# A change to a kernel

A Trainium2 kernel in Tile. Each change is traced through the code before it is run; then its result is given, and at the end why.

## The kernel

This version passes the check below. Parts that the changes do not touch are left out, as marked.

~~~python
from contextlib import ExitStack
import numpy as np
import concourse.bass as bass
import concourse.tile as tile
from concourse import mybir
from concourse._compat import with_exitstack
F32 = mybir.dt.float32
F16 = mybir.dt.float16
F32R = mybir.dt.float32r
BF = mybir.dt.bfloat16
I32 = mybir.dt.int32
AF = mybir.ActivationFunctionType
# ... lines 13 to 15 left out
PSUM = bass.MemoryType.PSUM
DRAM = bass.MemoryType.DRAM
W = 32
J = 3
EG = 128 * J
SG = 4
B = 8
F = 64
H = 4
D = H * F
C_EA, C_H, XW = 5, 69, 134
BIG = float(2.0 ** 100)
# ... lines 28 to 31 left out
DW = 12
DT_ = 10
# ... lines 34 to 38 left out
def plan(N, E):
    NB = N // 128 + 1
    NG = -(-E // EG)
    lo, hi = [], []
    for g in range(NG):
        nom = (g * EG * N) // E
        lo.append(max(0, min(nom - SLACK, NB * 128 - W)))
        hi.append(max(0, min(nom + SLACK, NB * 128 - W)))
    return NB, NG, lo, hi
def plan1(N, E):
    NB, NG, _, _ = plan(N, E)
    ng = min(NG, -(-int(NG * (1 - DENSE)) // SG) * SG)
    e0 = ng * EG
    nb = max(0, -(-(E - e0) // DE))
    lo, hi = [], []
    for k in range(nb):
        nom = ((e0 + k * DE) * N) // E
        lo.append(max(0, min(nom - SLACK, NB * 128)))
        hi.append(max(0, min(nom + SLACK, NB * 128)))
    return ng, nb, lo, hi
@with_exitstack
def gnn_kernel(ctx, tc, N, E, x_in, src_in, dst_in, dstp_in, dstn_in, base_in, lohi_in, srcd_in, dstd_in, strd_in, strp_in, based_in,
               lohid_in, iota_in, ea_in, cst_in, wcat_in, wec_in, wl2_in,
               wr_in, brow_in, attz_in, attrow_in, bout_in, gb_in, w1_in, b1_in, out):
    nc = tc.nc
    NB, NG, LO, HI = plan(N, E)
    NG1, ND, DLO, DHI = plan1(N, E)
    NTD = ND * DT_
    NDP = based_in.shape[1]
    NA = max(NB * DW, 128)
    NP = NB * 128
    NT = NG * J
    NGP = base_in.shape[1]
    SP = [ENG.SP]
    const = ctx.enter_context(tc.tile_pool(name="const", bufs=1))
# ... lines 74 to 82 stand in the diff
    TAB = [dram.tile([NP, H * 65], F32, name=f"TAB{i}") for i in range(2)]
    LAB = [dram.tile([NP, 69], F32, name=f"LAB{i}") for i in range(2)]
    SAB = [dram.tile([NP, F], F32, name=f"SAB{i}") for i in range(2)]
    SDB = [dram.tile([NP + 128, F], F32, name=f"SDB{i}") for i in range(2)]
    DT = dram.tile([NT, 128], BF, name="DT")
    FT = dram.tile([2, NT, 128], BF, name="FT")
    cst = const.tile([128, 547], F32, name="cst")
    nc.sync.dma_start(cst[:], cst_in)
    ident = cst[:, 0:128]
    nrow = cst[:, 128:129]
    nmask = cst[:, 129:130]
    iota = cst[:, 130:162]
    lowtri = cst[:, 290:418]
    identb = const.tile([128, 128], BF, name="identb")
    nc.vector.tensor_copy(identb[:], ident[:])
    ones = const.tile([128, 128], F32, name="ones")
    nc.vector.memset(ones[:], 1.0)
    onesb = const.tile([96, 128], BF, name="onesb")
    nc.vector.memset(onesb[:], 1.0)
    srcs = res.tile([128, NT], I32, name="srcs")
    nc.sync.dma_start(srcs[:], src_in)
    base_i = res.tile([1, NGP], I32, name="base_i")
    delta = res.tile([128, NG, J], BF, name="delta")
    last = res.tile([128, NG, J], BF, name="last")
    wcat = const.tile([128, D], F32, name="wcat")
    nc.scalar.dma_start(wcat[:], wcat_in)
    wl2 = const.tile([128, 2, F], F32, name="wl2")
    nc.scalar.dma_start(wl2[:], wl2_in)
    wr = const.tile([66, D], F32, name="wr")
# ... lines 112 to 119 stand in the diff
    nc.scalar.dma_start(b1b[:], b1_in.partition_broadcast(128))
    gbb = const.tile([128, 2, F], F32, name="gbb")
    nc.scalar.dma_start(gbb[:], gb_in.partition_broadcast(128))
    tmp = ctx.enter_context(ExitStack())
    tp = tmp.enter_context(tc.tile_pool(name="tmp", bufs=1))
    wec = tp.tile([128, D], F32, name="wec")
    nc.scalar.dma_start(wec[:], wec_in)
    whi = const.tile([128, D], F32R, name="whi")
    nc.vector.tensor_copy(whi[:], wec[:])
    wlo = const.tile([128, D], F32R, name="wlo")
    nc.vector.tensor_tensor(wlo[:], wec[:], whi[:], ALU.subtract)
    boutb = tp.tile([128, 5, F], F32, name="boutb")
    nc.scalar.dma_start(boutb[:], bout_in.partition_broadcast(128))
    browb = tp.tile([128, 2, D], F32, name="browb")
    nc.scalar.dma_start(browb[:], brow_in.partition_broadcast(128))
    bself = tp.tile([128, D], F32, name="bself")
    nc.vector.tensor_tensor(bself[:], browb[:, 0], browb[:, 1], ALU.add)
    def parts(row, n, name):
        p = const.tile([96, n], BF, name=name)
# ... lines 139 to 141 left out
        for q in range(3):
            nc.vector.tensor_copy(p[32 * q:32 * q + 1, :], r[:])
            if q < 2:
                nc.vector.tensor_tensor(r[:], r[:], p[32 * q:32 * q + 1, :], ALU.subtract)
        return p
    bparts = parts(bself[0:1], D, "bparts")
    wself = const.tile([128, D], F32, name="wself")
    nc.vector.tensor_copy(wself[64:128], wcat[64:128])
    nc.vector.tensor_tensor(wself[0:64], wcat[0:64], wr[0:64], ALU.add)
    bout = tp.tile([128, F], F32, name="bout")
    nc.vector.tensor_reduce(bout[:], boutb[:, 0:4].rearrange("p h f -> p f h"), AX.X, ALU.add)
    nc.vector.scalar_tensor_tensor(bout[:], bout[:], 0.25, boutb[:, 4], ALU.mult, ALU.add)
    boutp = parts(bout[0:1], F, "boutp")
    tmp.close()
    zero = const.tile([128, H * 65], F32, name="zero")
    nc.vector.memset(zero[:], 0.0)
    h0 = res.tile([128, NB, F], F32, name="h0")
    out0 = res.tile([128, NB, F], F32, name="out0")
    rdeg = res.tile([128, NB], F32, name="rdeg")
    h1 = h0
    if ND:
        based_i = res.tile([1, NDP], I32, name="based_i")
        dval = res.tile([128, NTD], F32, name="dval")
        dpos = res.tile([128, NTD], F32, name="dpos")
        dplc = res.tile([DT_ * DW, ND], F32, name="dplc")
    flag = res.tile([1, 2], I32, name="flag")
# ... lines 168 to 175 stand in the diff
        lohi = pre.tile([1, 2, NGP], F32, name="lohi")
        nc.sync.dma_start(lohi[:], lohi_in)
        di = pre.tile([128, NT], I32, name="di")
        nc.sync.dma_start(di[:], dst_in)
        bf = pre.tile([1, NGP], F32, name="bf")
        nc.vector.tensor_copy(bf[:], bi[:])
        nc.vector.tensor_tensor(bf[:], bf[:], lohi[:, 0], ALU.max)
        nc.vector.tensor_tensor(bf[:], bf[:], lohi[:, 1], ALU.min)
        nc.vector.tensor_copy(base_i[:], bf[:])
        df = pre.tile([128, NG, J], F32, name="df")
        nc.vector.tensor_copy(df.rearrange("p g j -> p (g j)"), di[:])
        for c in range(0, NG, 512):
            n = min(512, NG - c)
            pb = bank(psm, "misc")
            nc.tensor.matmul(pb[:, :n], ones[0:1, :], bf[:, c:c + n], start=True, stop=True)
            for j in range(J):
                nc.vector.tensor_tensor(df[:, c:c + n, j], df[:, c:c + n, j], pb[:, :n], ALU.subtract)
# ... lines 193 to 201 left out
        nc.vector.tensor_tensor(dq_[:], di[:], dn[:], ALU.subtract)
        nc.vector.tensor_scalar(ff[:, 0], dq_[:], -BIG, None, ALU.mult)
        ok = pre.tile([128, NT], F32, name="ok")
        nc.vector.tensor_scalar(ok[:], dq_[:], 0.0, None, ALU.is_lt, op1=ALU.add, accum_out=cnt[:])
        pc = bank(psm, "misc")
# ... lines 207 to 210 left out
        nc.vector.tensor_tensor(dq_[:], dn2[:], di[:], ALU.subtract)
        nc.vector.tensor_scalar(ff[:, 1], dq_[:], -BIG, None, ALU.mult)
        nc.vector.tensor_scalar(last.rearrange("p g j -> p (g j)"), dq_[:], 1.0, None, ALU.min)
        for c in range(0, NT, 128):
            n = min(128, NT - c)
            pt = bank(psm, "misc", BF)
            for k, v in enumerate((db, ff[:, 0], ff[:, 1])):
                nc.tensor.transpose(pt[:n, 128 * k:128 * (k + 1)], v[:, c:c + n], identb[:])
            dts = pre.tile([128, 3, 128], BF, name="dts", bufs=3)
            nc.scalar.copy(dts[:n].rearrange("p k c -> p (k c)"), pt[:n, :384])
# ... lines 221 to 224 left out
        pc = bank(psm, "misc")
        nc.tensor.matmul(pc[0:1, 0:1], cnt[:], ones[:, 0:1], start=True, stop=True)
        nc.vector.tensor_scalar(bad[:, 0:1], pc[0:1, 0:1], float(NG * EG), None, ALU.is_lt)
        nc.vector.tensor_tensor(bad[:, 0:1], bad[:, 0:1], bad[:, 2:3], ALU.add)
        if NG > 2:
            dd = pre.tile([1, NGP], F32, name="dd")
            nc.vector.tensor_tensor(dd[:, :NG - 2], bf[:, 2:NG], bf[:, :NG - 2], ALU.subtract)
            nc.vector.tensor_scalar(dd[:, :NG - 2], dd[:, :NG - 2], float(W), None, ALU.is_lt, op1=ALU.add,
                                    accum_out=bad[:, 1:2])
            nc.vector.tensor_tensor(bad[:, 0:1], bad[:, 0:1], bad[:, 1:2], ALU.add)
        if ND:
            def add_bad(v):
                nc.vector.tensor_tensor(bad[:, 0:1], bad[:, 0:1], v, ALU.add)
            def inside(v, n, m, top):
# ... lines 239 to 241 left out
                pc = bank(psm, "misc")
# ... lines 243 to 254 left out
            if ND > 2:
                db2 = pre.tile([1, NDP], F32, name="db2")
                nc.vector.tensor_tensor(db2[:, :ND - 2], bdf[:, 2:ND], bdf[:, :ND - 2], ALU.subtract)
                nc.vector.tensor_scalar(db2[:, :ND - 2], db2[:, :ND - 2], 128.0, None, ALU.is_lt, op1=ALU.add,
# ... lines 259 to 265 left out
            nc.sync.dma_start(tdi[:], strd_in.partition_broadcast(128))
# ... lines 267 to 277 left out
            nc.vector.tensor_tensor(d1[:], d1[:], d2[:], ALU.subtract)
            inside(d1[:], 128, NTD, DW)
            nc.vector.scalar_tensor_tensor(dval[:], dval[:], float(DW), d1[:], ALU.mult, ALU.add)
            pb = bank(psm, "misc")
            nc.tensor.matmul(pb[:DT_ * DW, :ND], ones[0:1, :DT_ * DW], bdf[:, :ND], start=True, stop=True)
            nc.vector.tensor_copy(dplc[:], tpi[:])
            nc.vector.tensor_tensor(dplc[:], dplc[:], pb[:DT_ * DW, :ND], ALU.subtract)
            nc.vector.tensor_scalar(dplc[:], dplc[:], cst[:DT_ * DW, 418:419], None, ALU.add)
# ... lines 286 to 290 left out
    def norm(wk, xv, hv, nb):
        s = wk.tile([128, nb], F32, name="ln_s")
        nc.vector.tensor_reduce(s[:], xv, AX.X, ALU.add)
        nc.vector.tensor_scalar(s[:], s[:], 1.0 / F, None, ALU.mult)
        xc = wk.tile([128, nb, F], F32, name="ln_xc")
        nc.vector.tensor_tensor(xc[:], xv, s[:].unsqueeze(2).to_broadcast([128, nb, F]), ALU.subtract)
# ... lines 297 to 299 left out
        nc.vector.tensor_reduce(v[:], sq[:], AX.X, ALU.add)
        nc.vector.tensor_scalar(v[:], v[:], 1.0 / F, LN_EPS, ALU.mult, ALU.add)
# ... lines 302 to 306 left out
    with tc.tile_pool(name="ln", bufs=2) as wk:
# ... lines 308 to 314 left out
    def bc(ap, n):
        a = [list(q) for q in ap.ap]
        return bass.AP(ap.tensor, ap.offset, [a[0], [0, n]] + a[1:])
    neu = zero[:]
    z69 = zero[:, :69]
    z64 = zero[:, :64]
    def init0(c, n):
        for i in range(2):
            nc.sync.dma_start(TAB[i].rearrange("(b p) w -> p b w", p=128)[:, c:c + n, :], bc(neu, n))
            nc.sync.dma_start(LAB[i].rearrange("(b p) w -> p b w", p=128)[:, c:c + n, :], bc(z69, n))
# ... lines 325 to 349 stand in the diff
        pass
    def att_load(wk, g, dtb, base):
        s = Group()
        s.g, s.gx, s.base, s.dtb = g, gx[:, g % RING], base, dtb
        s.xrw = wk.tile([96, D], BF, name="xrw", bufs=6)
        nc.sync.dma_start(s.xrw[:], XR[bass.ds(base, W)].rearrange("n q c -> q n c"))
        return s
    def att_hot(wk, pair):
        q, n = pair[0].g % SG, len(pair)
        oh = wk.tile([96, 2 * EG], BF, name="oh", bufs=3)
        nc.vector.tensor_scalar(oh[:, :n * EG], pair[0].dtb[:, q * EG:(q + n) * EG], nrow[:96], None, ALU.is_equal)
        for k, s in enumerate(pair):
            s.oh = oh[:, k * EG:(k + 1) * EG]
    def att_turn_x(wk, s):
        px = bank(ps, "xt")
        for j in range(J):
            turn(px[:, 128 * j:128 * (j + 1)], s.gx[:, j, C_EA:C_EA + 128], ident[:])
        s.xh = wk.tile([128, EG], F32R, name="xh", bufs=3)
        nc.scalar.copy(s.xh[:], px[:, :EG])
        s.xl = wk.tile([128, EG], F32R, name="xl", bufs=3)
        nc.vector.tensor_tensor(s.xl[:], px[:, :EG], s.xh[:], ALU.subtract)
    def att_lin(wk, s):
        py = psy.tile([128, 2, 512], F32, name="y", tag="y")
        for hf in range(2):
            nc.tensor.matmul(py[:, hf, :EG], s.xrw[:, 128 * hf:128 * (hf + 1)], s.oh, start=True, stop=False)
            for k, (w, x) in enumerate(((whi, s.xh), (wlo, s.xh), (whi, s.xl))):
                nc.tensor.matmul(py[:, hf, :EG], w[:, 128 * hf:128 * (hf + 1)], x[:], start=False, stop=(k == 2))
        t = wk.tile([128, 2, EG], F32, name="t", bufs=2)
        nc.scalar.mul(t[:], py[:, :, :EG], 0.2)
        s.lr = wk.tile([128, 2, EG], F32, name="lr", bufs=3)
        nc.vector.tensor_tensor(s.lr[:], py[:, :, :EG], t[:], ALU.max)
    def att_score(pair, S, k, end):
        for hf in range(2):
            for u in range(2):
# ... lines 384 to 396 stand in the diff
            turn(pm[:, 128 * j:128 * (j + 1)], t.m[:, 128 * j:128 * (j + 1)], ident[:])
        nk = (t.n + 1) // 2
        t.mt = wk.tile([128, J, 2, B // 2, H], F32, name="mt")
        nc.scalar.copy(t.mt.rearrange("p j u k h -> p (j u) h k")[:, :, :, :nk],
                       pm[:, :EG].rearrange("p (c h k) -> p c h k", h=H, k=16)[:, :, :, :nk])
    def soft_max_out(t):
        for u in range(min(2, t.n)):
            nk = (t.n - u + 1) // 2
            g = t.g0 + u
            for j in range(J):
                nc.vector.tensor_tensor(
# ... lines 408 to 419 stand in the diff
                       pe[:, :EG].rearrange("p (c k) -> p c k", k=16)[:, :, :nk])
    def att_weigh(wk, t, k):
        g, n = t.g0 + 2 * k, min(2, t.n - 2 * k)
        a = Group()
        a.g, a.n = g, n
        a.s0 = wk.tile([128, J, 2, W], F32, name="s0")
        nc.vector.tensor_tensor(a.s0[:, :, :n], iota.unsqueeze(1).unsqueeze(1).to_broadcast([128, J, n, W]),
                                delta[:, g:g + n, :].rearrange("p u j -> p j u").unsqueeze(3).to_broadcast([128, J, n, W]),
                                ALU.is_equal)
        if n == 1:
            nc.vector.memset(a.s0[:, :, 1], 0.0)
        a.wg = wk.tile([128, J * 2, H, W], F32, name="wg", bufs=2)
        nc.vector.tensor_tensor(a.wg[:], a.s0.rearrange("p j u n -> p (j u) n").unsqueeze(2).to_broadcast([128, J * 2, H, W]),
                                t.et[:, k].rearrange("p (c h) -> p c h", h=H).unsqueeze(3).to_broadcast([128, J * 2, H, W]),
                                ALU.mult)
        return a
    def att_sum(wk, a, sts):
        po = bank(ps, "o")
        for j in range(J):
            for u in range(a.n):
                nc.tensor.matmul(po[32 * u:32 * u + W, 130:199], a.s0[:, j, u], gx[:, (a.g + u) % RING, j, 0:C_H],
                                 start=(j == 0), stop=(j == J - 1))
        for u in range(a.n):
            for j in range(J):
                nc.tensor.matmul(po[:, 65 * u:65 * (u + 1)], a.wg[:, 2 * j + u].rearrange("p h n -> p (h n)"),
                                 gx[:, (a.g + u) % RING, j, C_H:XW], start=(j == 0), stop=(j == J - 1))
        o = wk.tile([128, 2, 65], F32, name="o", bufs=4)
        lo = wk.tile([64, C_H], F32, name="lo", bufs=4)
        nc.scalar.copy(o[:, :a.n].rearrange("p u c -> p (u c)"), po[:, :65 * a.n])
        nc.scalar.copy(lo[:32 * a.n], po[:32 * a.n, 130:199])
        for u in range(a.n):
            g = a.g + u
            nc.sync.dma_start(TAB[g % 2][bass.ds(sts[g].base, W)].rearrange("n (h c) -> h n c", h=H), o[:, u])
# ... lines 453 to 466 stand in the diff
        nc.vector.tensor_scalar(rdb, ls[:, 0:1], 1.0, None, ALU.max)
# ... lines 468 to 480 stand in the diff
            nc.tensor.matmul(py[:, c], wself[:, c], hxt[:], start=False, stop=True)
# ... lines 482 to 489 stand in the diff
        w = wk.tile([128, 3, H], F32, name="w", bufs=3)
        nc.vector.tensor_scalar(w[:, 0:2], G[:, :, :, 64], 0.5, -BIG, ALU.is_lt, ALU.mult)
        nc.vector.tensor_tensor(w[:, 0:2], w[:, 0:2], L[:, :, 0:4], ALU.add)
        nc.vector.tensor_copy(w[:, 2], pn[:, 0:H])
# ... lines 494 to 502 stand in the diff
        nc.vector.scalar_tensor_tensor(dn[:], wd[:, 0], SM_EPS, wd[:, 1], ALU.add, ALU.add)
        nc.vector.tensor_tensor(dn[:], dn[:], w[:, 2], ALU.add)
# ... lines 505 to 511 stand in the diff
        for i in range(2):
            gw = wk.tile([128, H, F], F32, name="gw")
            for h in range(H):
# ... lines 515 to 529 stand in the diff
        nc.scalar.copy(ob, po[:, :F])
    with tc.tile_pool(name="wk", bufs=2) as wk:
        xr_at, fin_at, ini_at = {}, {}, {}
        CI = 7
        NR = (NG + 1) // 2
        for b in range(NB):
            g = next((g for g in range(NG) if HI[g] + W > 128 * b), NG - 1)
            xr_at.setdefault(max(-1, g // 2 - 7), []).append(b)
            g = next((g for g in range(NG) if LO[g] >= 128 * (b + 1)), NG)
            fin_at.setdefault(min(NG - 1, g) // 2, []).append(b)
        for c in range(0, NB, CI):
            g = next((g for g in range(NG) if HI[g] + W > 128 * c), NG - 1)
            ini_at.setdefault(max(-1, g // 2 - 4), []).append((c, min(CI, NB - c)))
        dtbs, st, steps = {}, {}, []
# ... lines 544 to 546 left out
        fls = [wk.tile([128, 2, EG], BF, name=f"fl{k}", bufs=1) for k in range(2)]
# ... lines 548 to 551 left out
        def fetch(r):
            for g in pair(r):
                if g % SG == 0:
                    n = min(SG, NG - g)
                    dtb = dtbs[g // SG] = wk.tile([96, SG * EG], BF, name="dtb", bufs=3)
                    nc.sync.dma_start(dtb[:, :n * EG],
                                      DT[g * J:(g + n) * J].rearrange("t p -> (t p)").partition_broadcast(96))
                x = gx[:, g % RING]
                nc.sync.dma_start(x[:, :, C_EA:C_H], ea_in[g * EG:(g + 1) * EG].rearrange("(j p) f -> p j f", j=J))
# ... lines 561 to 564 left out
        def load(r):
            for g in pair(r):
# ... lines 567 to 569 left out
                                      skip_runtime_bounds_check_because="clamped to these bounds on the chip")
                st[g] = att_load(wk, g, dtbs[g // SG], base)
        def open_batch(g0):
            t = Group()
            t.g0, t.n = g0, min(B, NG - g0)
            t.fl = fls[g0 // B % 2]
            for u in range(min(2, t.n)):
                nk = (t.n - u + 1) // 2
                for h in range(H):
                    c = 64 * u + 16 * h
                    nc.sync.dma_start(t.fl[c:c + nk], FT[:, g0 * J:(g0 + t.n) * J].rearrange("q (g j) p -> g q (j p)", j=J)[u:t.n:2])
# ... lines 581 to 597 stand in the diff
                    pass
                steps.remove(k)
        for r in range(LEAD // 2):
            fetch(r)
        for c, n in ini_at[-1]:
            init0(c, n)
        for b in xr_at[-1]:
            for _ in xr_block(wk, b):
                pass
        for r in range(min(2, NR)):
            load(r)
# ... lines 609 to 618 stand in the diff
                    steps.append([(0, 0), xr_block(wk, b), ("xr", b)])
                fetch(i + LEAD // 2)
                if i + 2 < NR:
                    load(i + 2)
                now, nxt = pair(i), pair(i + 1)
                if len(now) > 0:
# ... lines 625 to 638 stand in the diff
                if len(now) > 1:
# ... lines 640 to 654 stand in the diff
                    for g in pair(a.g // 2):
                        del st[g]
                    for b in fin_at.get(a.g // 2, []):
                        sl = slice(128 * b, 128 * (b + 1))
                        steps.append([(0, 0), att_node(wk, h0[:, b, :], [TAB[k][sl] for k in range(2)],
                                                       [LAB[k][sl] for k in range(2)], out0[:, b, :], rdeg[:, b:b + 1]),
                                      ("node", b)])
                done, wait = done + wait, []
                if i + 2 < NR:
                    att_hot(wk, [st[g] for g in pair(i + 2)])
# ... lines 665 to 671 stand in the diff
        df = wk.tile([128, 1], F32, name="v_df")
        nc.vector.tensor_copy(df[:], dst)
        dw = wk.tile([128, 128], F32, name="v_dw")
        nc.vector.tensor_copy(dw[:], df[:].to_broadcast([128, 128]))
        pt = bank(psm, "misc")
        turn(pt[:, :128], dw[:], ident[:])
        eq = wk.tile([128, 128], F32, name="v_eq")
        nc.vector.tensor_scalar(eq[:], pt[:, :128], df[:], None, ALU.is_equal)
        tr = wk.tile([128, 128], F32, name="v_tr")
        nc.vector.tensor_tensor(tr[:], eq[:], lowtri, ALU.mult)
        rk = wk.tile([128, 1], F32, name="v_rk")
        nc.vector.tensor_reduce(rk[:], tr[:], AX.X, ALU.add)
        nc.vector.tensor_scalar(rk[:], rk[:], 1.0, float(1 << 21), ALU.min, ALU.mult)
        nc.vector.tensor_tensor(rk[:], rk[:], df[:], ALU.add)
        ri = wk.tile([128, 1], I32, name="v_ri")
        nc.vector.tensor_copy(ri[:], rk[:])
        return eq, ri
    def gather(out, table, idx):
        nc.gpsimd.indirect_dma_start(out=out, out_offset=None, in_=table[:],
                                     in_offset=bass.IndirectOffsetOnAxis(ap=idx, axis=0))
    def scatter(table, idx, src):
        nc.gpsimd.indirect_dma_start(out=table[:], out_offset=bass.IndirectOffsetOnAxis(ap=idx, axis=0),
                                     in_=src, in_offset=None, bounds_check=NP - 1, oob_is_err=False)
    def indices(wk, g):
        ix = wk.tile([128, 2, J], I32, name="v_ix")
        nc.sync.dma_start(ix[:, 0, :], src_in.rearrange("p (g j) -> p g j", j=J)[:, bass.ds(g, 1), :])
        nc.sync.dma_start(ix[:, 1, :], dst_in.rearrange("p (g j) -> p g j", j=J)[:, bass.ds(g, 1), :])
# ... lines 699 to 705 stand in the diff
        gather(hs[:, 0:F], TH, src)
        nc.vector.tensor_copy(hs[:, F:2 * F], ea[:, j, :])
        hd = wk.tile([128, F], F32, name="v_hd")
        gather(hd[:], TH, dst)
        st = wk.tile([128, H, 65], F32, name="v_st")
        gather(st.rearrange("p h c -> p (h c)"), TAB[0], dst)
        lt = wk.tile([128, 69], F32, name="v_lt")
        gather(lt[:], LAB[0], dst)
        pt = bank(psm, "misc")
        turn(pt[:, 0:128], hs[:], ident[:])
        turn(pt[:64, 128:256], hd[:], ident[:])
        xt = wk.tile([128, 128], F32, name="v_xt")
        nc.vector.tensor_copy(xt[:], pt[:, 0:128])
        ht = wk.tile([66, 128], F32, name="v_ht")
        nc.vector.memset(ht[:], 1.0)
        nc.vector.tensor_copy(ht[0:64, :], pt[:64, 128:256])
        py = bank(psm, "misc")
        nc.tensor.matmul(py[:, :D], xt[:], wcat[:], start=True, stop=False)
        nc.tensor.matmul(py[:, :D], ht[:], wr[:], start=False, stop=True)
        t = wk.tile([128, D], F32, name="v_t")
        nc.scalar.mul(t[:], py[:, :D], 0.2)
        nc.vector.tensor_tensor(t[:], py[:, :D], t[:], ALU.max)
        nc.vector.tensor_tensor(t[:], t[:], attb[:], ALU.mult)
        al = wk.tile([128, H], F32, name="v_al")
        nc.vector.tensor_reduce(al[:], t.rearrange("p (h f) -> p h f", h=H), AX.X, ALU.add)
        mk = wk.tile([128, 128], F32, name="v_mk")
        nc.vector.tensor_scalar(mk[:], eq[:], BIG, -BIG, ALU.mult, ALU.add)
        nm = wk.tile([128, H], F32, name="v_nm")
        for h in range(H):
            aw = wk.tile([128, 128], F32, name="v_aw")
            nc.vector.tensor_copy(aw[:], al[:, h:h + 1].to_broadcast([128, 128]))
            pa = bank(psm, "misc")
            turn(pa[:, :128], aw[:], ident[:])
            nc.vector.tensor_tensor(aw[:], pa[:, :128], mk[:], ALU.add)
            nc.vector.tensor_reduce(nm[:, h:h + 1], aw[:], AX.X, ALU.max)
        om = wk.tile([128, H], F32, name="v_om")
        nc.vector.tensor_scalar(om[:], st[:, :, 64], 0.5, -BIG, ALU.is_lt, ALU.mult)
        nc.vector.tensor_tensor(om[:], om[:], lt[:, 0:4], ALU.add)
        nc.vector.tensor_tensor(nm[:], nm[:], om[:], ALU.max)
        wo = wk.tile([128, 2, H], F32, name="v_wo")
        nc.vector.tensor_tensor(wo[:, 0, :], om[:], nm[:], ALU.subtract)
        nc.vector.tensor_tensor(wo[:, 1, :], al[:], nm[:], ALU.subtract)
        nc.scalar.activation(wo[:], wo[:], AF.Exp)
        r = wk.tile([128, H, 65], F32, name="v_r")
        nc.vector.tensor_tensor(r[:, :, 0:64], hs[:, 0:F].unsqueeze(1).to_broadcast([128, H, F]),
                                wo[:, 1, :].unsqueeze(2).to_broadcast([128, H, F]), ALU.mult)
        nc.vector.tensor_copy(r[:, :, 64], wo[:, 1, :])
        po = bank(psm, "misc")
        nc.tensor.matmul(po[:, :H * 65], eq[:], r.rearrange("p h c -> p (h c)"), start=True, stop=True)
        nc.vector.tensor_tensor(st[:], st[:], wo[:, 0, :].unsqueeze(2).to_broadcast([128, H, 65]),
                                ALU.mult)
        nc.vector.tensor_tensor(st[:], st[:], po[:, :H * 65].rearrange("p (h c) -> p h c", h=H),
                                ALU.add)
        nc.vector.tensor_copy(lt[:, 0:4], nm[:])
        pl = bank(psm, "misc")
        e1 = wk.tile([128, 65], F32, name="v_e1")
        nc.vector.memset(e1[:, 0:1], 1.0)
        nc.vector.tensor_copy(e1[:, 1:65], ea[:, j, :])
        nc.tensor.matmul(pl[:, :65], eq[:], e1[:], start=True, stop=True)
        nc.vector.tensor_tensor(lt[:, 4:69], lt[:, 4:69], pl[:, :65], ALU.add)
        scatter(TAB[0], ri[:], st.rearrange("p h c -> p (h c)"))
        scatter(LAB[0], ri[:], lt[:])
    n_g = nc.values_load(flag[0:1, 0:1], min_val=0, max_val=NG,
                         skip_runtime_bounds_check_because="0 or the number of groups")
# ... lines 770 to 775 stand in the diff
                nc.sync.dma_start(rows(LAB[i], b), z69)
        with tc.For_i(0, n_g, 1) as g:
            ix = indices(wk, g)
            ea = wk.tile([128, J, F], F32, name="v_ea")
# ... lines 780 to 786 stand in the diff
            ob = wk.tile([128, F], F32, name="v_ob")
            rb = wk.tile([128, 1], F32, name="v_rb")
            for _ in att_node(wk, hb[:], [rows(t, b) for t in TAB], [rows(t, b) for t in LAB], ob[:], rb[:]):
                pass
            nc.vector.tensor_copy(out0[:, bass.ds(b, 1), :], ob[:].unsqueeze(1))
            nc.vector.tensor_copy(rdeg[:, bass.ds(b, 1)], rb[:])
    late = ctx.enter_context(tc.tile_pool(name="late", bufs=1))
    xs = late.tile([128, NB, F], F32, name="xs")
    for c in range(0, NB, CH):
        nb = min(CH, NB - c)
# ... lines 797 to 800 left out
    with tc.tile_pool(name="io", bufs=1) as io:
        iof = io.tile([128, NA], F32, name="iof")
        nc.sync.dma_start(iof[:], iota_in.partition_broadcast(128))
        nc.vector.tensor_copy(iota16[:], iof[:])
    with tc.tile_pool(name="mid", bufs=1) as wk:
        nc.vector.tensor_scalar(out0[:, NB - 1, :], out0[:, NB - 1, :], nmask, None, ALU.mult)
        s = wk.tile([128, F], F32, name="bn_s")
        nc.vector.tensor_reduce(s[:], out0.rearrange("p b f -> p f b"), AX.X, ALU.add)
        pm = bank(psm, "misc")
# ... lines 810 to 812 left out
        nc.vector.tensor_tensor(out0[:], out0[:], mu[:].unsqueeze(1).to_broadcast([128, NB, F]), ALU.subtract)
# ... lines 814 to 817 left out
        nc.vector.tensor_reduce(v[:], sq.rearrange("p b f -> p f b"), AX.X, ALU.add)
        pv = bank(psm, "misc")
        nc.tensor.matmul(pv[:, :F], ones[:], v[:], start=True, stop=True)
        sd = wk.tile([128, F], F32, name="sd")
        nc.vector.tensor_scalar(sd[:], pv[:, :F], 1.0 / N, BN_EPS, ALU.mult, ALU.add)
# ... lines 823 to 825 left out
        with tc.tile_pool(name="midc", bufs=2) as wc:
            for c in range(0, NB, CH):
# ... lines 828 to 830 left out
                nc.vector.tensor_tensor(ov, ov, gbb[:, 1].unsqueeze(1).to_broadcast([128, nb, F]), ALU.add)
                xv = xs[:, c:c + nb, :]
                nc.vector.scalar_tensor_tensor(xv, ov, 0.0, xv, ALU.max, ALU.add)
# ... lines 834 to 836 left out
                nc.scalar.copy(row[:, :, 0, :], hv)
                nc.vector.tensor_tensor(row[:, :, 1, :], hv, row[:, :, 0, :], ALU.subtract)
                nc.sync.dma_start(TH1.rearrange("(b p) w -> p b w", p=128)[:, c:c + nb, :],
                                  out0[:, c:c + nb, :])
    psa = ctx.enter_context(tc.tile_pool(name="psa", bufs=5, space=PSUM))
    psd = ctx.enter_context(tc.tile_pool(name="psd", bufs=1, space=PSUM))
    def sage_group(wk, g, gy, base):
# ... lines 844 to 847 left out
        po = bank(psm, "misc")
        for j in range(J):
            for i in range(2):
                nc.tensor.matmul(po[0:32, 0:64], s0[:, j, :], gy[:, q, j, i, :],
                                 start=(j == 0 and i == 0), stop=(j == J - 1 and i == 1))
        o = wk.tile([32, F], F32, name="o1", bufs=4)
        nc.scalar.copy(o[:], po[0:32, 0:64])
# ... lines 855 to 857 left out
    def dense_tile(wk, t, at, k):
# ... lines 859 to 862 left out
        for c in range(3):
# ... lines 864 to 867 left out
            pa = bank(psa, "cnt")
            nc.tensor.matmul(pa[:, :n], ohp[:], oha[:, a0 * DW:a1 * DW], start=True, stop=True)
            eng = nc.vector.tensor_copy if c == 2 and t % 2 else nc.scalar.copy
            eng(at[:, a0:a1, k * DW:(k + 1) * DW], pa[:, :n].rearrange("p (a n) -> p a n", n=DW))
    def dense_sum(wk, k, at, base):
        M = DT_ * DW
        pd = bank(psd, "dsum")
        for a in range(NB):
            nc.tensor.matmul(pd[:M, :128], at[:, a, :], h16[:, a].rearrange("p t f -> p (t f)"),
                             start=(a == 0), stop=(a == NB - 1))
            if (a + 1) * DT_ // NB != a * DT_ // NB and a < NB - 1:
                yield
        ds = wk.tile([M, 128], F32, name="ds")
        nc.scalar.copy(ds[:], pd[:M, :128])
        pl = wk.tile([M, 128], F32, name="pl")
        nc.vector.tensor_scalar(pl[:], iota128[:M], dplc[:, k:k + 1], None, ALU.is_equal)
        po = bank(psm, "misc")
        for i in range(2):
            nc.tensor.matmul(po[:, :F], pl[:], ds[:, i * F:(i + 1) * F], start=(i == 0), stop=(i == 1))
        o = wk.tile([128, F], F32, name="od")
        nc.scalar.copy(o[:], po[:, :F])
        nc.sync.dma_start(SDB[k % 2][bass.ds(base, 128)], o[:])
    def sage_node(wk, hb, xb, rdb, sabs, ob):
        n = len(sabs)
        S = wk.tile([128, 4, F], F32, name="S")
        for i in range(n):
            nc.scalar.dma_start(S[:, i, :], sabs[i])
        for i in range(1, n):
            nc.vector.tensor_tensor(S[:, 0, :], S[:, 0, :], S[:, i, :], ALU.add)
        hx = wk.tile([128, 128], F32, name="hx1")
        nc.vector.tensor_scalar(hx[:, 0:64], S[:, 0, :], rdb, None, ALU.mult)
        nc.vector.tensor_copy(hx[:, 64:128], hb)
        pt = bank(psm, "misc")
        turn(pt[:, :128], hx[:], ident[:])
        hxt = wk.tile([128, 128], F32, name="hxt1")
        nc.scalar.copy(hxt[:], pt[:, :128])
        po = bank(psm, "misc")
        nc.tensor.matmul(po[:, :F], hxt[:], w1[:], start=True, stop=True)
        o = wk.tile([128, F], F32, name="of")
        nc.vector.tensor_tensor(o[:], po[:, :F], xb, ALU.add)
        nc.vector.tensor_tensor(o[:], o[:], b1b[:], ALU.add)
# ... lines 909 to 913 left out
    with tc.tile_pool(name="wk1", bufs=2) as wk:
        per = NTD / max(1, NG1)
        gys, at = {}, None
# ... lines 917 to 929 left out
        def step():
            if sums and next(sums[0], 1):
                sums.pop(0)
# ... lines 933 to 935 left out
        done = set()
        inited = [set(), set()]
        def init(tabs, which, top):
            end = NB + which
            for b in range(min(end, top)):
                if b not in inited[which]:
                    n = min(7, end - b)
                    for i in range(2):
                        nc.scalar.dma_start(tabs[i].rearrange("(b p) w -> p b w", p=128)[:, b:b + n, :], bc(z64, n))
                    inited[which].update(range(b, b + n))
        if ND:
            inited[1].update(range(DLO[0] // 128))
        for g in range(NG1 + 1):
# ... lines 949 to 955 left out
            while t < (NTD if g >= NG1 - 1 else min(NTD, int(per * (g + 1)))):
                if t % DT_ == 0:
                    at = wk.tile([128, NB, DT_ * DW], F16, name="at")
                    init(SDB, 1, (DHI[k] + 128 + 127) // 128)
                dense_tile(wk, t, at, t % DT_)
                t += 1
                step()
                if t % DT_ == 0:
                    base = nc.values_load(based_i[0:1, k:k + 1], engines=SP, min_val=DLO[k], max_val=DHI[k],
                                          skip_runtime_bounds_check_because="clamped to these bounds on the chip")
                    while sums:
                        step()
                    sums.append(dense_sum(wk, k, at, base))
                    k += 1
            while g == NG1 and sums:
                step()
            for b in range(NB):
                if b in done:
                    continue
                tabs, g1, k1 = touched(b)
                if g1 <= g - 1 and k1 <= k - 3 or g == NG1:
                    done.add(b)
                    sl = slice(128 * b, 128 * (b + 1))
                    sage_node(wk, h1[:, b, :], xs[:, b, :], rdeg[:, b:b + 1], [t_[sl] for t_ in tabs], out[sl, :])
    with tc.tile_pool(name="slow1", bufs=1) as wk:
        with tc.For_i(0, n_b, 1) as b:
            nc.sync.dma_start(rows(SAB[0], b), z64)
        with tc.For_i(0, n_g, 1) as g:
            ix = indices(wk, g)
            for j in range(J):
                eq, ri = same(wk, ix[:, 1, j:j + 1])
# ... lines 987 to 989 left out
                gather(hs.bitcast(F32).rearrange("p t w -> p (t w)"), TH1, ix[:, 0, j:j + 1])
                st = wk.tile([128, F], F32, name="v_s1")
                gather(st[:], SAB[0], ix[:, 1, j:j + 1])
                po = bank(psm, "misc")
                for i in range(2):
                    nc.tensor.matmul(po[:, :F], eh[:], hs[:, i, :], start=(i == 0), stop=(i == 1))
                nc.vector.tensor_tensor(st[:], st[:], po[:, :F], ALU.add)
                scatter(SAB[0], ri[:], st[:])
# ... lines 998 to 1007 left out
def layout(inputs):
    a = {k: np.ascontiguousarray(inputs[k]) for k in _INS}
    N, E = a["x"].shape[0], a["src"].shape[0]
    NB, NG, LO, HI = plan(N, E)
    NP, EP, NGP = NB * 128, NG * EG, -(-NG // SG) * SG
# ... lines 1013 to 1025 left out
    prev[::EG], nxt[EG - 1::EG] = -1, N + 1
# ... lines 1027 to 1029 left out
    base[0, :NG] = dst[::EG]
# ... lines 1031 to 1036 left out
    e0, n = NG1 * EG, ND * DE
# ... lines 1038 to 1043 left out
    r["strd"] = d1[::128].copy()
# ... lines 1045 to 1052 left out
    ea = np.zeros((EP, F), np.float32)
    ea[:E] = a["edge_attr_64"]
    r["ea"] = ea
# ... lines 1056 to 1072 left out
    for h in range(H):
        attz[64 * (h % 2):64 * (h % 2) + 64, h // 2, 15 + 16 * (h % 2)] = a["L0_gnn_att"][h]
    r["attz"] = attz
    r["attrow"] = a["L0_gnn_att"].reshape(D)
    r["bout"] = np.concatenate([a["L0_gnn_b_l"].reshape(H, F), a["L0_gnn_bias"][None]], 0)
# ... lines 1078 to 1081 left out
def kernel(**inputs):
# ... lines 1083 to 1089 left out
    for name, a in lay.items():
        arrays[f"in_{name}_dram"] = a
        args.append(nc.dram_tensor(f"in_{name}_dram", a.shape, _mybir.dt.from_np(a.dtype), kind="ExternalInput").ap())
    args.append(nc.dram_tensor("out_0_dram", (NP, F), F32, kind="ExternalOutput").ap())
# ... lines 1094 to 1097 left out
~~~

## The check

Each version is built for the chip and then run in the instruction-level simulator with its race detector on. The run must end, and the outputs must be finite and agree with the reference within bounds. A version can fail by a data race, a semaphore race, a deadlock, NaN or inf, wrong values, a read of memory that it has not written, or a refusal by the build. The simulator fills memory that was never written with NaN and refuses most reads of bytes that still belong to an earlier tile. Tile gives a tile its slot at its first write; tiles of one tag take their slots in the order in which the code first writes them, while other ready work may be reordered; a deadlock over slots is found when the kernel is built.

## Change 1, to the kernel above

~~~diff
--- before.py
+++ after.py
@@ -74,9 +74,6 @@
     res = ctx.enter_context(tc.tile_pool(name="res", bufs=1))
     dram = ctx.enter_context(tc.tile_pool(name="dram", bufs=1, space=DRAM))
     first = ExitStack()
-    ps = first.enter_context(tc.tile_pool(name="ps", bufs=1, space=PSUM))
-    psy = first.enter_context(tc.tile_pool(name="psy", bufs=2, space=PSUM))
-    psm = first.enter_context(tc.tile_pool(name="psm", bufs=1, space=PSUM))
     TH = dram.tile([NP, F], F32, name="TH")
     TH1 = dram.tile([NP, F], F32, name="TH1")
     XR = dram.tile([NP, 3, D], BF, name="XR")
@@ -112,8 +109,6 @@
     nc.scalar.dma_start(wr[:], wr_in)
     attz = const.tile([128, 2, 47], F32, name="attz")
     nc.scalar.dma_start(attz[:], attz_in)
-    attb = const.tile([128, D], F32, name="attb")
-    nc.scalar.dma_start(attb[:], attrow_in.partition_broadcast(128))
     w1 = const.tile([128, F], F32, name="w1")
     nc.scalar.dma_start(w1[:], w1_in)
     b1b = const.tile([128, F], F32, name="b1b")
@@ -168,8 +163,17 @@
     def bank(pool, tag, dt=F32):
         n = 512 if dt == F32 else 1024
         return pool.tile([128, n], dt, name=tag, tag=tag)
+    halves = {}
+    def half():
+        if halves.get("of") is not psm:
+            halves.update(of=psm, bank=bank(psm, "misc"), n=0)
+        halves["n"] += 1
+        n = 256 * (halves["n"] % 2)
+        return halves["bank"][:, n:n + 256]
     def turn(out_, in_, idn):
         nc.tensor.transpose(out_, in_, idn)
+    early = ExitStack()
+    psm = early.enter_context(tc.tile_pool(name="psm0", bufs=2, space=PSUM))
     with tc.tile_pool(name="pre", bufs=1) as pre:
         bi = pre.tile([1, NGP], I32, name="bi")
         nc.sync.dma_start(bi[:], base_in)
@@ -325,25 +329,28 @@
     def init1(c, n):
         for i in range(2):
             nc.scalar.dma_start(SAB[i].rearrange("(b p) w -> p b w", p=128)[:, c:c + n, :], bc(z64, n))
+    early.close()
+    ps = first.enter_context(tc.tile_pool(name="ps", bufs=1, space=PSUM))
+    psy = first.enter_context(tc.tile_pool(name="psy", bufs=2, space=PSUM))
+    psm = first.enter_context(tc.tile_pool(name="psm", bufs=1, space=PSUM))
     hts = [const.tile([66, 128], F32, name=f"hts{i}") for i in range(2)]
     for t in hts:
         nc.vector.memset(t[:], 1.0)
     def xr_block(wk, b):
-        yield 0, 1
-        pt = bank(psm, "misc")
+        yield 0, 0
+        pt = half()
         turn(pt[:64, :128], h0[:, b, :], ident[:])
         ht = hts[b % 2]
         nc.scalar.copy(ht[0:64, :], pt[:64, :128])
-        yield 335, 1
-        px = bank(psm, "misc")
+        yield 335, 2
+        px = half()
         nc.tensor.matmul(px[:, :D], ht[:], wr[:], start=True, stop=True)
         xr = wk.tile([128, 3, D], BF, name="xr")
         rr = wk.tile([128, D], F32, name="rr")
         nc.scalar.copy(xr[:, 0, :], px[:, :D])
         nc.vector.tensor_tensor(rr[:], px[:, :D], xr[:, 0, :], ALU.subtract)
-        yield 0, 0
+        yield 335, 2
         nc.scalar.copy(xr[:, 1, :], rr[:])
-        yield 335, 0
         nc.vector.tensor_tensor(xr[:, 2, :], rr[:], xr[:, 1, :], ALU.subtract)
         nc.sync.dma_start(XR[b * 128:(b + 1) * 128], xr[:])
     class Group:
@@ -384,13 +391,15 @@
                 c = 32 * (2 * u + hf)
                 nc.tensor.matmul(S[c:c + 32, :EG], attz[:, hf, 15 - k:47 - k], pair[min(u, len(pair) - 1)].lr[:, hf, :],
                                  start=(k == 0), stop=end)
-    def soft_max(wk, t):
-        f = wk.tile([128, EG], F32, name="f", bufs=1)
-        nc.vector.tensor_tensor_scan(f[:], t.fl[:, 0], t.S[:, :EG], -BIG, ALU.add, ALU.max)
+    def soft_copy(wk, t):
+        t.s = wk.tile([128, EG], F32, name="s", bufs=1)
+        nc.scalar.copy(t.s[:], t.S[:, :EG])
+    def soft_scan(wk, t):
+        t.f = wk.tile([128, EG], F32, name="f", bufs=1)
+        nc.vector.tensor_tensor_scan(t.f[:], t.fl[:, 0], t.s[:], -BIG, ALU.add, ALU.max)
         t.m = wk.tile([128, EG], F32, name="m", bufs=1)
-        nc.vector.tensor_tensor_scan(t.m[:, ::-1], t.fl[:, 1, ::-1], f[:, ::-1], -BIG, ALU.add, ALU.max)
-        t.d = wk.tile([128, EG], F32, name="d", bufs=1)
-        nc.vector.tensor_tensor(t.d[:], t.S[:, :EG], t.m[:], ALU.subtract)
+        nc.vector.tensor_tensor_scan(t.m[:, ::-1], t.fl[:, 1, ::-1], t.f[:, ::-1], -BIG, ALU.add, ALU.max)
+        nc.vector.tensor_tensor(t.s[:], t.s[:], t.m[:], ALU.subtract)
     def soft_turn_m(wk, t):
         pm = bank(ps, "o")
         for j in range(J):
@@ -408,12 +417,11 @@
                     gx[:, g % RING:g % RING + 2 * nk - 1:2, j, 0:H], t.mt[:, j, u, :nk],
                     last[:, g:g + 2 * nk - 1:2, j].unsqueeze(2).to_broadcast([128, nk, H]), ALU.mult)
     def soft_exp(wk, t):
-        t.ex = wk.tile([128, EG], F32, name="ex", bufs=1)
-        nc.scalar.activation(t.ex[:], t.d[:], AF.Exp)
+        nc.scalar.activation(t.f[:], t.s[:], AF.Exp)
     def soft_turn_e(wk, t):
         pe = bank(ps, "o")
         for j in range(J):
-            turn(pe[:, 128 * j:128 * (j + 1)], t.ex[:, 128 * j:128 * (j + 1)], ident[:])
+            turn(pe[:, 128 * j:128 * (j + 1)], t.f[:, 128 * j:128 * (j + 1)], ident[:])
         nk = (t.n + 1) // 2
         t.et = wk.tile([128, B // 2, J * 2 * H], F32, name="et")
         nc.scalar.copy(t.et[:, :nk].rearrange("p k c -> p c k"),
@@ -453,14 +461,12 @@
             nc.sync.dma_start(LAB[g % 2][bass.ds(sts[g].base, W)], lo[32 * u:32 * (u + 1)])
     def att_node(wk, hb, tabs, labs, ob, rdb):
         yield 0, 0
-        G = wk.tile([128, 2, H, 65], F32, name="G", bufs=3)
-        L = wk.tile([128, 2, 69], F32, name="L", bufs=3)
+        G = wk.tile([128, 2, H, 65], F32, name="G", bufs=4)
+        L = wk.tile([128, 2, 69], F32, name="L", bufs=4)
         for i in range(2):
             nc.sync.dma_start(G[:, i].rearrange("p h c -> p (h c)"), tabs[i])
             nc.sync.dma_start(L[:, i, :], labs[i])
-        yield 0, 0
-        yield 0, 0
-        yield 450, 0
+        yield 450, 4
         ls = wk.tile([128, 65], F32, name="ls")
         hx = wk.tile([128, 128], F32, name="hx", bufs=3)
         nc.vector.tensor_tensor(ls[:], L[:, 0, 4:69], L[:, 1, 4:69], ALU.add)
@@ -468,13 +474,13 @@
         nc.vector.reciprocal(rdb, rdb)
         nc.vector.tensor_scalar(hx[:, 64:128], ls[:, 1:65], rdb, None, ALU.mult)
         nc.scalar.copy(hx[:, 0:64], hb)
-        yield 0, 1
-        pt = bank(psm, "misc")
+        yield 0, 2
+        pt = half()
         turn(pt[:, :128], hx[:], ident[:])
         hxt = wk.tile([128, 128], F32, name="hxt")
         nc.scalar.copy(hxt[:], pt[:, :128])
-        yield 335, 1
-        py = bank(psm, "misc")
+        yield 335, 2
+        py = half()
         for hf in range(2):
             c = slice(128 * hf, 128 * (hf + 1))
             nc.tensor.matmul(py[:, c], bparts[:, c], onesb[:], start=True, stop=False)
@@ -482,8 +488,8 @@
         t = wk.tile([128, D], F32, name="yt")
         nc.scalar.mul(t[:], py[:, :D], 0.2)
         nc.vector.tensor_tensor(t[:], py[:, :D], t[:], ALU.max)
-        yield 300, 1
-        pn = bank(psm, "misc")
+        yield 300, 2
+        pn = half()
         for hf in range(2):
             nc.tensor.matmul(pn[:, 2 * hf:2 * hf + 2], t[:, 128 * hf:128 * (hf + 1)], attz[:, hf, 15:47:16],
                              start=True, stop=True)
@@ -494,9 +500,8 @@
         nm = wk.tile([128, H], F32, name="nm")
         nc.vector.tensor_reduce(nm[:], w.rearrange("p i h -> p h i"), AX.X, ALU.max)
         nc.vector.tensor_tensor(w[:], w[:], nm[:].unsqueeze(1).to_broadcast([128, 3, H]), ALU.subtract)
-        yield 0, 0
+        yield 420, 2
         nc.scalar.activation(w[:], w[:], AF.Exp)
-        yield 420, 0
         wd = wk.tile([128, 2, H], F32, name="wd")
         nc.vector.tensor_tensor(wd[:], w[:, 0:2], G[:, :, :, 64], ALU.mult)
         dn = wk.tile([128, H], F32, name="dn")
@@ -505,7 +510,7 @@
         nc.vector.reciprocal(dn[:], dn[:])
         nc.vector.scalar_tensor_tensor(w[:], w[:], 1.0 / H, dn[:].unsqueeze(1).to_broadcast([128, 3, H]), ALU.mult,
                                        ALU.mult)
-        yield 335, 0
+        yield 335, 2
         a = wk.tile([128, D], F32, name="a", bufs=2)
         for h in range(H):
             nc.scalar.mul(a[:, F * h:F * (h + 1)], hx[:, 0:64], w[:, 2, h:h + 1])
@@ -515,15 +520,15 @@
                 nc.scalar.mul(gw[:, h], G[:, i, h, 0:64], w[:, i, h:h + 1])
             nc.vector.tensor_tensor(a[:], a[:], gw.rearrange("p h f -> p (h f)"), ALU.add)
             if i == 0:
-                yield 335, 0
-        yield 0, 1
-        pa = bank(psm, "misc")
+                yield 335, 1
+        yield 0, 2
+        pa = half()
         for i in range(2):
             turn(pa[:, 128 * i:128 * (i + 1)], a[:, 128 * i:128 * (i + 1)], ident[:])
         at = wk.tile([128, 2, 128], F32, name="at")
         nc.scalar.copy(at.rearrange("p i n -> p (i n)"), pa[:, :256])
-        yield 0, 1
-        po = bank(psm, "misc")
+        yield 0, 2
+        po = half()
         nc.tensor.matmul(po[:, :F], onesb[:], boutp[:], start=True, stop=False)
         for i in range(2):
             nc.tensor.matmul(po[:, :F], at[:, i, :], wl2[:, i, :], start=False, stop=(i == 1))
@@ -581,17 +586,19 @@
             t.S = bank(ps, "S")
             return t
         credit = [0]
+        turn_no = [0]
         def step(budget=BUDGET // 2):
             credit[0] = min(credit[0] + budget, 2 * budget)
-            pe = 0
+            turn_no[0] += 1
             for k in list(steps):
-                (c, p), gen, _ = k
-                if c <= max(credit[0], 0) and pe + p <= 1:
+                (c, at), gen, _ = k
+                if c <= max(credit[0], 0) and at <= turn_no[0]:
                     credit[0] -= c
-                    pe += p
-                    k[0] = next(gen, None)
-                    if k[0] is None:
+                    v = next(gen, None)
+                    if v is None:
                         steps.remove(k)
+                    else:
+                        k[0] = v[0], turn_no[0] + v[1]
         def finish(what):
             for k in [k for k in steps if k[2] == what]:
                 for _ in k[1]:
@@ -609,10 +616,10 @@
             att_hot(wk, [st[g] for g in pair(r)])
         for g in pair(0):
             att_turn_x(wk, st[g])
-        bat, soft, todo, wait, done = None, None, [], [], []
+        bat, soft, todo, wait, done = None, [], [], [], []
         with tc.manual_schedule(engines={ENG.PE, ENG.Activation, ENG.DVE}):
             i = 0
-            while i < NR or bat or soft or todo or wait or done:
+            while i <= NR or soft or todo or wait or done:
                 for c, n in ini_at.get(i, []):
                     init0(c, n)
                 for b in xr_at.get(i, []):
@@ -625,14 +632,18 @@
                     att_lin(wk, st[now[0]])
                 if len(nxt) > 0:
                     att_turn_x(wk, st[nxt[0]])
-                if soft:
-                    soft_turn_m(wk, soft)
                 if 1 <= i <= NR:
                     p = pair(i - 1)
                     if p[0] % B == 0:
                         bat = open_batch(p[0])
-                    end = p[-1] == bat.g0 + bat.n - 1
-                    att_score([st[g] for g in p], bat.S, (p[0] % B) // 2, end)
+                    att_score([st[g] for g in p], bat.S, (p[0] % B) // 2, p[-1] == bat.g0 + bat.n - 1)
+                    if p[-1] == bat.g0 + bat.n - 1:
+                        soft.append([0, bat])
+                for k in soft:
+                    if k[0] == 1:
+                        soft_turn_m(wk, k[1])
+                    if k[0] == 2:
+                        soft_turn_e(wk, k[1])
                 if todo:
                     wait.append(att_weigh(wk, *todo.pop(0)))
                 step()
@@ -640,15 +651,17 @@
                     att_lin(wk, st[now[1]])
                 if len(nxt) > 1:
                     att_turn_x(wk, st[nxt[1]])
-                if soft:
-                    soft_turn_e(wk, soft)
-                    soft_max_out(soft)
-                    todo += [(soft, q) for q in range((soft.n + 1) // 2)]
-                    soft = None
-                if 1 <= i <= NR and end:
-                    soft_max(wk, bat)
-                    soft_exp(wk, bat)
-                    soft, bat = bat, None
+                for k in soft:
+                    if k[0] == 0:
+                        soft_copy(wk, k[1])
+                        soft_scan(wk, k[1])
+                    if k[0] == 1:
+                        soft_exp(wk, k[1])
+                        soft_max_out(k[1])
+                    if k[0] == 2:
+                        todo += [(k[1], q) for q in range((k[1].n + 1) // 2)]
+                    k[0] += 1
+                soft = [k for k in soft if k[0] < 3]
                 if done:
                     a = done.pop(0)
                     att_sum(wk, a, st)
@@ -665,7 +678,7 @@
                 step()
                 i += 1
         while steps:
-            step(1e9)
+            step(10 ** 9)
     first.close()
     psm = ctx.enter_context(tc.tile_pool(name="psm2", bufs=2, space=PSUM))
     def same(wk, dst):
@@ -699,7 +712,7 @@
         return ix
     def rows(t, b):
         return t.rearrange("(b p) w -> b p w", p=128)[bass.ds(b, 1)].rearrange("b p w -> (b p) w")
-    def slow_att_tile(wk, g, j, ix, ea):
+    def slow_att_tile(wk, g, j, ix, ea, attb):
         src, dst = ix[:, 0, j:j + 1], ix[:, 1, j:j + 1]
         eq, ri = same(wk, dst)
         hs = wk.tile([128, 2 * F], F32, name="v_hs")
@@ -770,6 +783,8 @@
     n_b = nc.values_load(flag[0:1, 1:2], min_val=0, max_val=NB,
                          skip_runtime_bounds_check_because="0 or the number of blocks")
     with tc.tile_pool(name="slow", bufs=1) as wk:
+        attb = wk.tile([128, D], F32, name="attb")
+        nc.sync.dma_start(attb[:], attrow_in.partition_broadcast(128))
         with tc.For_i(0, n_b, 1) as b:
             for i in range(2):
                 nc.sync.dma_start(rows(TAB[i], b), neu)
@@ -780,7 +795,7 @@
             nc.sync.dma_start(ea[:], ea_in.rearrange("(g j p) f -> g p j f", p=128, j=J)[bass.ds(g, 1)]
                               .rearrange("g p j f -> (g p) j f"))
             for j in range(J):
-                slow_att_tile(wk, g, j, ix, ea)
+                slow_att_tile(wk, g, j, ix, ea, attb)
         with tc.For_i(0, n_b, 1) as b:
             hb = wk.tile([128, F], F32, name="v_hb")
             nc.vector.tensor_copy(hb[:].unsqueeze(1), h0[:, bass.ds(b, 1), :])
~~~

### Trace

1. The hunks in order.
- `ps`, `psy`, `psm` open later; PSUM pool `psm0` (bufs=2) serves the preamble under `early`.
- `attb` leaves `const`.
- New `half()`: 256-column halves of one "misc" bank.
- `xr_block` and `att_node` use `half()`; yields become (cost, delay); `G`, `L` go to bufs=4.
- `soft_max` splits into `soft_copy` (new tag "s") and `soft_scan`; tags "d", "ex" go; Exp writes `t.f`.
- `step` runs by `turn_no`; the limit `pe + p <= 1` goes.
- `soft` becomes a three-stage list; the loop condition changes; `step(10 ** 9)`.
- `attb` is loaded in pool "slow" and passed to `slow_att_tile`.

2. PSUM banks. Preamble: `psm0` "misc" × 2 = 2 banks, closed by `early.close()`. Main phase: `ps` has xt, o, S = 3; `psy` has 2 × [128,2,512] fp32 = 4; `psm` 1. Total 8, the number of banks per partition. After `first.close()`: psm2 2, psa 5, psd 1 = 8. Closures read `psm` at call time, so `pre` gets psm0. Lines 308 to 314 are left out; they run before `early.close()`, with psm0 bound. `hts` is allocated in `const` afterwards, an SBUF pool, unaffected.

3. `half()` in the main phase. The first call allocates one tile with n=0, then n=1 gives columns 256:512; the next gives 0:256. Every caller needs at most 256 columns: `px[:, :D]` D=256, `py[:, c]` up to 256, `pa[:, :256]`, `pn[:, 0:H]`, `po[:, :F]`. Can a half be overwritten while another generator still needs it? Each use is written and read between two yields: `pt` by `scalar.copy`, `px` by copy and subtract, `py` by `mul` and `max`, `pn` by `tensor_copy(w[:, 2], ...)`, `pa` and `po` by a copy. Segments are traced whole, so each reader precedes the next writer, and Tile orders them on one tile.

4. Bank collision between halves. A TensorE write to 0:256 could meet a ScalarE read of 256:512. The Trainium skill, PSUM — Partial Sum Buffer, says two engines on one bank and quadrant collide even at disjoint columns. Both halves are slices of one tensor, and Tile serializes any same-bank pair of two engines within a tensor. Do two row tiles write the bank? `bparts` (96 partitions), `wr` (66), `wself` and `hx` (128) all start at partition 0, so the tile row is always 0. The single tile closes this.

5. Written-bits. `start=True` clears the bits of the whole bank. The open groups are `py` (bparts with start, wself with stop, per hf) and `po` (three matmuls). Each lies inside one segment, the loop is under `tc.manual_schedule` for PE, and matmuls complete in program order. No other start falls inside a group. Data of the other half stays readable after a clear. The tail `while steps` runs outside the manual schedule; there a start on the other half would have to be moved into a two- or three-matmul group whose operands are ready together. Nothing printed forces it.

6. `half()` after `first.close()`. `att_node` in the slow `For_i` sees psm2, so `halves.get("of") is not psm` allocates a new "misc" tile inside that loop body. It holds one of 2 slots and no other "misc" tile is made in that body. In "slow1" and `sage_node` only `bank` is used. No stale bank is reached.

7. Softmax timeline, B=8, four pairs a batch. Batch 0 opens at i=1 and its last `att_score` is at i=4, appending [0,bat].
- i=4, second half: `soft_copy` (S→s), `soft_scan` (f, m, s−=m); k=1.
- i=5: batch 1 opens on tag S, whose only reader is `soft_copy` at i=4. `soft_turn_m` reads m; then `soft_exp` writes f from s, `soft_max_out`; k=2.
- i=6: `soft_turn_e` reads f, writes `et`; todo filled; removed.
- i=8: batch 1 writes s, f, m anew, after their last readers at i=5, 6, 5.
A short last batch of one pair: the previous batch ends at i=e, the last at e+1. At e+1 the list order gives the older batch `soft_exp` (reads s, writes f), then the newer `soft_scan` allocates f with bufs=1, while the older f is still read by `soft_turn_e` at e+2. ScalarE work behind that scan would then stand ahead of PE's turn, a slot cycle. It needs NG % 8 in {1,2}; N and E are not printed, so this is conditional. With two pairs left the new f comes at e+2 second half, after the turn.

8. The in-place `tensor_tensor(t.s, t.s, t.m)` has matching partitions and addresses. `tensor_tensor_scan` now has two SBUF inputs, both starting at partition 0, as the compiler requires.

9. One trip of extra delay. Before, todo filled at e+1; now at e+2. `att_weigh` runs at e+3…e+6 and `att_sum` one trip later, e+4…e+7. `et` has bufs=2: batch n's is read until e+6, batch n+1's is written at e+6, batch n+2's at e+10. `wg` and `s0` (2 slots): weigh at i, moved to done, summed at i+1, so two are live. `st[g].base` stays until `del st[g]`.

10. The ring `gx[:, g % RING]`. Batch 0: pair 0 is summed at i=8 (before: 7). `fetch(i + LEAD // 2)` at trip i writes pair i+LEAD/2 at the top of the trip. At i=8 that is pair 8+LEAD/2, before the sum of pair 0, so RING/2 must exceed 8+LEAD/2; the passing code needed more than 7+LEAD/2. The strided slice in `soft_max_out` runs up to 8 groups without wrap, which suits a multiple of 8. With such a RING the new bound fails only if 16+LEAD equals RING exactly. RING and LEAD are in left-out lines.

11. Generator pacing. `xr_block` takes 0+2+2 turns plus budget, about 3 trips, started 7 pairs ahead with `load(i + 2)`; 5 trips are available, and `finish` exists for forcing. `hts[b % 2]` is held 2 turns; block b+2 starts later by several pairs. `G`, `L` gain a slot; `att_node` spans about 4+7×2+1 = 19 turns, near 10 trips. `hx`, `w` (3 slots) and `t`, `a`, `at` (2) are held across yields, so overlap depends on blocks finishing per trip, which needs N and E. In the tail, `turn_no` rises on each call, so delays expire.

12. Loop end and `attb`. `i <= NR` covers the last score at i=NR; `bat` no longer gates. `attb` is DMA-written in "slow" before the loops that read it. SBUF: +2656 bytes for G and L, −1536 from two tags lost and one gained, `attb` 1024 moved; the total cannot be formed.

13. Weighing. No fault is certain from the printed lines. Possible ones, in order: a slot deadlock at build (step 7's short batch, step 11's overlap), a ring overrun giving wrong values (step 10), then space. The riskiest new access is the shared bank, closed by `halves.update(of=psm, bank=bank(psm, "misc"), n=0)` making it one tracked tile. The forecast is a pass.

Verdict before the run: it passes the check (chance of passing: 62 in 100).

### Result

The version passed the check.

## Why change 1 passed

A near version deadlocked:

~~~text
DeadlockException: Deadlock detected!
Tile s_36674 (needed by I-36675, InstTensorCopy from kernel.py::396) is waiting for a slot of tag 's' (without tag= or offset=, a tile's tag is its name) of pool 'wk' (bufs=1); all of that tag's slots are held by s_36602.
Tile o_36716 (needed by I-36717, InstMatmult from kernel.py::448) is waiting for a slot of tag 'o' (without tag= or offset=, a tile's tag is its name) of pool 'ps' (bufs=1); all of that tag's slots are held by o_36676.
If the tiles on a line above must be live at the same time, raise bufs= for their tag or give some of them another tag.
  line 1109, in kernel: with _tile.TileContext(nc) as tc:
~~~

From that version to this one:

~~~diff
--- before.py
+++ after.py
@@ -639,5 +639,4 @@
                     att_score([st[g] for g in p], bat.S, (p[0] % B) // 2, p[-1] == bat.g0 + bat.n - 1)
                     if p[-1] == bat.g0 + bat.n - 1:
-                        soft_copy(wk, bat)
                         soft.append([0, bat])
                 for k in soft:
@@ -655,4 +654,5 @@
                 for k in soft:
                     if k[0] == 0:
+                        soft_copy(wk, k[1])
                         soft_scan(wk, k[1])
                     if k[0] == 1:
~~~

The tightest place is tag 's' (bufs=1) when a batch ends one trip after the one before. The near version calls `soft_copy(wk, bat)` right after `att_score`, in the first half of the trip. The older `s` is last read by `soft_exp` in the second half of that trip. Both run on ScalarE under `tc.manual_schedule`, so s_36674 waits for s_36602, whose reader stands behind it.

The second line follows from the first. o_36676 is likely `pm` of `soft_turn_m`, traced next. Its `nc.scalar.copy` sits behind the stuck copy, so o_36716, `po` of `att_sum` (line 448 is its first matmul), gets no bank. With two or more pairs in the batch the older `s` is already free, so the wait on 's' fits only a last batch of one pair.

The rule comes from the message and the code: under a manual schedule, with one slot, every reader of the old tile on the engine that makes the next first write must come before that write. Here `soft_copy(wk, k[1])` stands in the second `for k in soft` loop, where the older batch's `soft_exp` comes first.

The new `f` does wait for `soft_turn_e` of the next trip. VectorE stalls there. The turn needs `soft_exp` and the ScalarE copies that free bank "o", and none of them needs the scan. PE also runs, ahead of the turn, what `step()` traces in between, and that could wait on VectorE through the shared bank. Which segments fall there depends on sizes that are not printed; the build found no cycle. The near version gave no program; this version on a chip is not run.

The trace in hindsight. Step 7 looked at the deciding place and put the older `soft_exp` first, but never closed tag 's' for the one-pair batch. It left that batch as conditional; the message shows it is real for these inputs. False in step 7: "ScalarE work behind that scan would then stand ahead of PE's turn, a slot cycle". The scan is on VectorE, the ScalarE work that the turn needs does not depend on it, and the build found no cycle. Step 13 put a slot deadlock at the short batch first among the possible faults, yet named the shared bank the riskiest access; the near version broke on 's'. Steps 2, 10, 11 and 12 rested on left-out lines or sizes; the pass settles ring, overlap and space for these inputs in this check.

To carry over. When a pipeline stage with a bufs=1 tag moves under a manual schedule, run the shortest last batch by hand and check, engine by engine, that the old tile's last reader is issued before the new tile's first write. If it is issued later on another engine, follow what that reader needs before calling it a cycle.
